# A change to a kernel

A Trainium2 kernel in raw Bass. Each change is traced through the code before it is run; then its result is given, and at the end why.

## The inputs

From the reference program:

~~~python
kernel_name = 'mk_decoder_postln_d1_seqx_r2_e0f250'
~~~

The reference program's inputs, by name, type and shape:

~~~text
x: float32 [8, 512, 512]
ctx_1024: float32 [8, 512, 512]
L0_attn_decay_logit: float32 [512]
L0_attn_W: float32 [512, 512]
L0_attn_b: float32 [512]
L0_attn_conv_w: float32 [512, 1, 5]
L0_attn_conv_b: float32 [512]
L0_xattn_igate_w: float32 [8, 1536]
L0_xattn_igate_b: float32 [8]
L0_xattn_fgate_w: float32 [8, 1536]
L0_xattn_fgate_b: float32 [8]
L0_xattn_ln_scale: float32 [512]
L0_ffn_r1_w: float32 [256, 518]
L0_ffn_r1_b: float32 [256]
L0_ffn_r2_w: float32 [32, 256]
L0_ffn_w_up: float32 [32, 2048, 512]
L0_ffn_w_down: float32 [32, 512, 1024]
L0_ffn_a_up: float32 [16, 256, 512]
L0_ffn_a_down: float32 [16, 512, 128]
~~~

## The kernel

This version passes the check below. Parts that the changes do not touch are left out, as marked.

~~~python
from contextlib import ExitStack
import concourse.bass as bass
from concourse import mybir
F32 = mybir.dt.float32
BF16 = mybir.dt.bfloat16
I32 = mybir.dt.int32
U32 = mybir.dt.uint32
ALU = mybir.AluOpType
ACT = mybir.ActivationFunctionType
AX = mybir.AxisListType
P = 128
NB, T, D = 8, 512, 512
C = D // P
TB = T // P
NT = NB * TB
TAPS, PAD = 5, 2
NH, DH = 8, 64
NE, NG = 32, 16
RH = D // 2
RM = RH // P
INTER, AINT = 1024, 128
J = INTER // P
CAP = int(1.25 * NB * T / NE)
CAP2 = CAP - P
NTOK = NB * T
NSTAT = 6
GATE = 40
VW = DH + 1
PVN = 96
LN_EPS, CELL_EPS, SPARSE, A_SCALE = 1e-5, 1e-6, 1e-6, 0.05
AFTER = [512, 896, 1152]
AFTERW = [384, 256, 128]
SCW = 1280
MAXBIT = 29
class Batch:
    def __init__(self, t, off):
        self.t, self.off, self.slot = t, off, off % 2
    def __add__(self, k):
        return Batch(self.t, self.off + k)
    def __sub__(self, k):
        return Batch(self.t, self.off - k)
    def line(self, per, k=0):
        fixed = self.off * per + k
        return fixed if isinstance(self.t, int) else self.t * per + fixed
    def landed(self, dmas=1):
        fixed = 16 * dmas * (self.off // 2 + 1)
        return fixed if isinstance(self.t, int) else self.t * (8 * dmas) + fixed
class Steps:
    def __init__(self, sem, names, lead=0):
        self.sem, self.names, self.lead, self.next = sem, names, lead, 0
        self.index = {n: i for i, n in enumerate(names)}
    def __call__(self, name):
        assert self.names[self.next] == name, (name, self.names[self.next])
        self.next = (self.next + 1) % len(self.names)
        return self.sem
    def at(self, name, b):
        per = len(self.names)
        return self.sem, b.line(per, self.lead * per + self.index[name] + 1)
    def start(self, eng):
        if self.lead:
            eng.sem_inc(self.sem, self.lead * len(self.names))
class Room:
    def __init__(self, arena, size, used=0):
        self.arena, self.size, self.used = arena, size, used
# ... lines 65 to 79 left out
def run_pipeline(eng, step):
    full = dict(a=True, s=True, r=True, x1=True, x2=True)
    step(Batch(0, 0), **full | dict(s=False, r=False))
    step(Batch(0, 1), **full | dict(r=False))
    with eng.Fori(0, (NB - 4) // 2) as i:
        t = i * 2
        for p in range(2):
            step(Batch(t, 2 + p), **full)
    step(Batch(0, NB - 2), **full | dict(x2=False))
    step(Batch(0, NB - 1), **full | dict(x1=False, x2=False))
    step(Batch(0, NB), **full | dict(a=False, x1=False, x2=False))
    step(Batch(0, NB + 1), **full | dict(a=False, s=False, x1=False, x2=False))
def run_experts(eng, expert):
    expert(Batch(0, 0), True, False)
    expert(Batch(0, 1), False, False)
    with eng.Fori(0, (NE - 4) // 2) as i:
        t = i * 2
        for p in range(2):
            expert(Batch(t, 2 + p), False, False)
    expert(Batch(0, NE - 2), False, False)
    expert(Batch(0, NE - 1), False, True)
def decoder_kernel(nc, xT_d, kT_d, v_d, decay_d, WT_d, b_d, cw_d, cb_d, wi_d, wf_d, ib_d, fb_d, ln_d,
                   r1x_d, r1s_d, r1b_d, r2_d, wup_d, wdn_d, aup_d, adn_d, out_d):
    x2_d = nc.dram_tensor("x2_rows", (NTOK + CAP, D), F32, kind="Internal").ap()
    acc_d = nc.dram_tensor("acc_rows", (NTOK + CAP, D), F32, kind="Internal").ap()
    ctx = ExitStack()
    with ctx:
        def sem(name):
            return ctx.enter_context(nc.semaphore(name))
        every = {e: [] for e in ("tensor", "vector", "scalar", "pool")}
        def steps(name, names, lead=3):
            p = Steps(sem(name), names, lead)
            every[name.split("_")[-1]].append(p)
            return p
        held = sem("held")
        def hold(eng):
            eng.sem_inc(held, 1)
        def start(eng, name):
            for p in every[name]:
                p.start(eng)
        ROOM = 51520
        arena = ctx.enter_context(nc.sbuf_tensor("arena", [P, ROOM], F32))
        keep_t = ctx.enter_context(nc.sbuf_tensor("keep", [P, 1684], F32))
        bank = [ctx.enter_context(nc.psum_tensor(f"bank{i}", [P, 512], F32)) for i in range(8)]
# ... lines 124 to 141 left out
        WT = room.take(C, D)
# ... lines 143 to 157 left out
        ST = room.take(C, T)
# ... lines 159 to 164 left out
        ND = 3
        Dm = [room.take(SCW) for _ in range(ND)]
        x2 = [room.take(TB, D) for _ in range(2)]
        x2T = room.take(C, T)
        hg = room.take(RM, T)
# ... lines 170 to 196 left out
        mvr = room.take(TB, 2)
        vr = room.take(2, TB)
        st6 = room.take(TB, NSTAT)
        junk = zeros.bitcast(BF16).rearrange("p (a d) -> p a d", a=TB)
        zeros = zeros[:, 0:D]
        lg = room.take(TB, NE)
        nmx = room.take(TB)
        pr = room.take(TB, NE)
        top8 = room.take(TB, 8)
        at8 = room.take(TB, 8, dt=U32)
        ex2 = room.take(TB, 2)
        oh0 = room.take(TB, NE)
        oh1 = room.take(TB, NE)
        wsum = room.take(TB)
        Wb = bank[0:2]
        Tb = bank[2]
        Sb = bank[3:5]
        Bb = bank[5]
        Pb = bank[6:8]
        ld_c = sem("ld_consts")
        ld_x = sem("ld_x")
        ld_k = sem("ld_k")
        ld_z = [sem(f"ld_kz{i}") for i in range(2)]
        ld_v = [sem(f"ld_v{i}") for i in range(2)]
        st_x2 = sem("st_x2")
        st_acc = sem("st_acc")
        st_dum = sem("st_dummy_rows")
        cs_v = steps("const_vector", ["zero", "misc", "dec1", "dec2", "gkv", "tap"], 0)
        cs_a = steps("const_scalar", ["dec"], 0)
        cs_p = steps("const_pool", ["ident0", "ident"] + [f"sel{q}" for q in range(4)] + ["iota"], 0)
        re_a = steps("ret_scalar", [x for c in range(C) for x in (f"u{c}", f"cv{c}")])
        re_v = steps("ret_vector", [x for c in range(C) for x in
                                    [f"scan{c}"] + [f"tap{k}_{c}" for k in range(TAPS - 1)]])
        re_t = steps("ret_tensor", [f"w{tb}" for tb in range(TB)])
        n1_a = steps("ln1_scalar", [f"raw{tb}" for tb in range(TB)])
        n1_v = steps("ln1_vector", [f"bn{tb}" for tb in range(TB)] + ["aggr"] + [f"out{tb}" for tb in range(TB)])
        n1_p = steps("ln1_pool", ["eps", "rstd"])
        qt_t = steps("qT_tensor", [f"t{tb}" for tb in range(TB)])
        qt_a = steps("qT_scalar", [f"q{tb}" for tb in range(TB)])
        ga_t = steps("gate_tensor", ["gates", "cols"])
        ga_a = steps("gate_scalar", ["ig", "fx", "exp", "log", "hi", "m0", "mid", "gcol", "ng", "en"])
        ga_v = steps("gate_vector", ["abs", "min", "logf", "cum", "g", "max", "neg", "r1", "lo"])
        bc_t = steps("max_tensor", [f"bc{h}" for h in range(NH)])
        at_t = steps("att_tensor", [f"s{h}_{i}" for h in range(NH) for i in range(3)])
        pv_t = steps("pv_tensor", [f"pv{h}" for h in range(NH)])
        at_a = steps("att_scalar", [x for h in range(NH) for x in (f"relu{h}", f"exp{h}")])
        at_p = steps("att_pool", [f"mask{h}" for h in range(NH)])
        at_v = steps("att_vector", [f"mul{h}_{i}" for h in range(NH) for i in range(3)])
        ev_v = steps("ev_vector", [x for h in range(NH) for x in (f"neg{h}", f"den{h}", f"eps{h}", f"rec{h}", f"out{h}")])
        l2_v = steps("ln2_vector", ["bn2", "aggr2", "scaled", "sum", "bn3", "aggr3"] +
# ... lines 247 to 254 left out
        b0 = Batch(0, 0)
        bl = Batch(0, NB - 1)
        xc = xT[:, :, PAD:PAD + T]
        room2 = Room(arena, ROOM)
# ... lines 259 to 278 left out
        emp = room2.take(2 * NE)
        off = room2.take(1)
        slot = room2.take(2, NT)
        shi = room2.take(2, NT)
# ... lines 283 to 301 left out
        Yb = bank[6:8]
        ld_wu = [sem(f"ld_wup{i}") for i in range(2)]
        ld_wd = [sem(f"ld_wdown{i}") for i in range(2)]
        ld_au = [sem(f"ld_aup{i}") for i in range(2)]
        ld_ad = [sem(f"ld_adown{i}") for i in range(2)]
        ld_g = [sem(f"gathered{i}") for i in range(2)]
        st_y = sem("scattered")
        NSEL = MAXBIT + 1
        se_v = steps("sel_vector", ["scT0", "scT1", "lo", "thr"] +
                     [x for i in range(NSEL) for x in (f"cmp{i}", f"bit{i}", f"lo{i}", f"thr{i}")] +
                     ["gt", "need", "off", "eqthr", "eq", "eqscan", "eqoff", "eqok", "eqsel", "sel", "scan",
                      "selbase", "masked", "posT0", "posT1", "oh0", "pr0", "s0", "oh1", "pr1", "s1",
                      "hi", "lo_", "hi2"], 0)
        se_p = steps("sel_pool", ["blk0", "blk1", "low1", "blk2", "blk3", "low2", "blk4", "blk5", "low3", "blk6",
                                  "blk7", "iotas"], 0)
        se_t = steps("sel_tensor", ["scT0", "scT1"] + [f"cnt{i}" for i in range(NSEL)] +
                     ["gtc", "eqo", "selo", "posT0", "posT1"], 0)
        li_v = steps("list_vector", [f"w{i}" for i in range(2 * NT)], 0)
        li_t = steps("list_tensor", [f"m{i}" for i in range(2 * NT)], 0)
        lf_v = steps("listfin_vector", ["tid", "w", "empty", "fill", "idx"], 0)
        up_t = steps("up_tensor", [f"up{j}" for j in range(J + 1)], 2)
        up_a = steps("up_scalar", [f"silu{j}" for j in range(J + 1)], 2)
        up_v = steps("up_vector", [f"mul{j}" for j in range(J + 1)], 2)
        xr_t = steps("rowsin_tensor", ["x0", "x1"], 2)
        xr_a = steps("rowsin_scalar", ["x0", "x1"], 2)
        dn_t = steps("down_tensor", ["d0", "d1"], 2)
        dn_a = steps("down_scalar", ["d0", "d1"], 2)
        yr_t = steps("rowsout_tensor", ["y0", "y1"], 2)
        yr_v = steps("rowsout_vector", ["y0", "y1"], 2)
        ig_p = steps("gatherindex_pool", ["copy"])
        is_p = steps("scatterindex_pool", ["copy"])
        ld_f = [sem(f"ld_fin{i}") for i in range(2)]
        st_f = [sem(f"st_fin{i}") for i in range(2)]
        fi_v = steps("fin_vector", ["bn", "aggr", "out"], 2)
        fi_p = steps("fin_pool", ["eps", "rstd"], 2)
        NCONST = 18
        block = ctx.enter_context(nc.Block())
        @block.sync
        def _(sp):
            sp.wait_ge(*cs_v.at("misc", b0))
            for dst, src in ((WT, WT_d), (wgq[:, :, 0:NH], wi_d[:, 0:C]), (wgk[:, :, 0:NH], wi_d[:, C:2 * C]),
                             (wgv[:, :, 0:NH], wi_d[:, 2 * C:]), (wgq[:, :, 32:GATE], wf_d[:, 0:C]),
                             (wgk[:, :, 32:GATE], wf_d[:, C:2 * C]), (wgv[:, :, 32:GATE], wf_d[:, 2 * C:]),
                             (gbias[0:NH], ib_d), (gbias[32:GATE], fb_d), (a_dec, decay_d), (cw, cw_d),
                             (cb, cb_d), (rb, b_d), (lns, ln_d.to_broadcast([P, D])), (r1x, r1x_d),
                             (r1s[0:NSTAT], r1s_d), (r1b, r1b_d), (r2, r2_d)):
                sp.dma_start(dst, src).then_inc(ld_c, 16)
            def load_x(b):
                sp.wait_ge(*re_v.at(f"tap{TAPS - 2}_{C - 1}", b - 1))
                sp.dma_start(xc, xT_d[b.line(1)]).then_inc(ld_x, 16)
            def load_context(b):
                sp.wait_ge(*ga_t.at("gates", b - 1))
                sp.dma_start(kT, kT_d[b.line(1)]).then_inc(ld_k, 16)
                sp.wait_ge(*pv_t.at(f"pv{NH - 1}", b - 2))
                for r in range(2):
                    half = slice(r * DH, (r + 1) * DH)
                    sp.dma_start(kz[b.slot][half, r], kT_d[b.line(1), half]).then_inc(ld_z[b.slot], 16)
                for tb in range(TB):
                    dst = va[b.slot][:, tb, 0:NH * VW].rearrange("p (h w) -> p h w", h=NH)[:, :, 0:DH]
                    sp.dma_start(dst, v_d[b.line(1), :, tb]).then_inc(ld_v[b.slot], 16)
            def store_x2(b):
                sp.wait_ge(*l2_v.at(f"out{TB - 1}", b))
                for rows, done in ((x2_d, st_x2), (acc_d, st_acc)):
                    dst = rows[0:NTOK].rearrange("(n a p) d -> n p a d", a=TB, p=P)[b.line(1)]
                    sp.dma_start(dst, x2[b.slot]).then_inc(done, 16)
            def step(n, a, s, r, x1, x2):
                if r:
                    store_x2(n - 2)
                if a:
                    load_context(n)
                if x2:
                    load_x(n + 2)
            load_x(b0)
            for rows in (x2_d, acc_d):
                sp.dma_start(rows[NTOK:NTOK + P], zeros).then_inc(st_dum, 16)
                sp.dma_start(rows[NTOK + P:], zeros[0:CAP2]).then_inc(st_dum, 16)
            load_x(b0 + 1)
            run_pipeline(sp, step)
            sp.wait_ge(*ro_v.at("save", bl))
            sp.wait_ge(*ro_t.at("lg", bl))
            sp.wait_ge(st_x2, 16 * NB)
            sp.wait_ge(st_acc, 16 * NB)
            def load_expert(e, pair):
                s = e.slot
                sp.wait_ge(*up_t.at(f"up{J - 1}", e - 2))
                sp.dma_start(wu[s], wup_d[e.line(1)]).then_inc(ld_wu[s], 16)
                sp.wait_ge(*up_t.at(f"up{J}", e - 2))
                sp.dma_start(au[s], aup_d[pair]).then_inc(ld_au[s], 16)
                sp.wait_ge(*dn_t.at("d1", e - 2))
                sp.dma_start(wd[s], wdn_d[e.line(1)]).then_inc(ld_wd[s], 16)
                sp.dma_start(ad[s], adn_d[pair]).then_inc(ld_ad[s], 16)
            for p in range(2):
                load_expert(Batch(0, p), 0)
            with sp.Fori(0, NE // 2 - 1) as i:
                t, pair = i * 2, i + 1
                for p in range(2):
                    load_expert(Batch(t, 2 + p), pair)
            def load_fin(b):
                src = acc_d[0:NTOK].rearrange("(n a p) d -> n p a d", a=TB, p=P)[b.line(1)]
                sp.dma_start(fin[b.slot], src).then_inc(ld_f[b.slot], 16)
            def store_fin(b):
                sp.wait_ge(*fi_v.at("out", b))
                dst = out_d[b.line(1)].rearrange("(a p) d -> p a d", p=P)
                sp.dma_start(dst, fin[b.slot]).then_inc(st_f[b.slot], 16)
            sp.wait_ge(st_y, 32 * NE)
            load_fin(Batch(0, 0))
            load_fin(Batch(0, 1))
            with sp.Fori(0, (NB - 2) // 2) as i:
                t = i * 2
                for p in range(2):
                    b = Batch(t, p)
                    store_fin(b)
                    sp.wait_ge(st_f[p], b.landed())
                    load_fin(b + 2)
            for p in range(2):
                store_fin(Batch(0, NB - 2 + p))
            for p in range(2):
                sp.wait_ge(st_f[p], Batch(0, NB - 2 + p).landed())
        @block.tensor
        def _(pe):
# ... lines 422 to 425 left out
            def broadcast_max(b, h):
                if h == 0:
                    pe.wait_ge(*ga_v.at("lo", b))
                    pe.wait_ge(*ga_a.at("mid", b))
                    pe.wait_ge(*at_a.at(f"exp{NH - 1}", b - 1))
                else:
                    pe.wait_ge(*at_a.at(f"exp{h - 1}", b))
                pe.matmul(Bb[:, :], sel[:, h, :], bfs[b.slot], start=True, stop=True).then_inc(bc_t(f"bc{h}"), 1)
# ... lines 434 to 447 left out
            def queries(b):
                for tb in range(TB):
                    w = Wb[tb % 2]
                    pe.wait_ge(*n1_v.at(f"out{tb}", b))
                    if tb >= 2:
                        pe.wait_ge(*qt_a.at(f"q{tb - 2}", b))
                    else:
                        pe.wait_ge(*ro_a.at(f"x{tb + 2}", b - 2))
                    for c in range(C):
                        m = pe.transpose(w[:, c * P:(c + 1) * P], x1[b.slot][:, tb, c * P:(c + 1) * P], ident)
                    m.then_inc(qt_t(f"t{tb}"), 1)
            def gates(b):
                pe.wait_ge(*qt_a.at(f"q{TB - 1}", b))
                pe.wait_ge(ld_k, b.line(16, 16))
                pe.wait_ge(*ga_a.at("gcol", b - 1))
                for c in range(C):
                    pe.matmul(Tb[0:GATE, :], wgq[:, c, :], qT[b.slot][:, c, :], start=(c == 0), stop=False)
                for c in range(C):
                    m = pe.matmul(Tb[0:GATE, :], wgk[:, c, :], kT[:, c, :], start=False, stop=(c == C - 1))
                m.then_inc(ga_t("gates"), 1)
            def gate_columns(b):
                pe.wait_ge(*ga_v.at("neg", b))
                pe.wait_ge(*ro_a.at("lg", b - 2))
                hold(pe)
                for tb in range(TB):
                    m = pe.transpose(Tb[:, tb * GATE:(tb + 1) * GATE], gm[0:GATE, tb * P:(tb + 1) * P],
                                     ident[0:GATE, 0:GATE])
                m.then_inc(ga_t("cols"), 1)
            def scores(b, h, chunks):
                if (h, chunks[0]) == (0, 0):
                    pe.wait_ge(ld_z[b.slot], b.landed(2))
                own = [(tb * P, P, tb, tb) for tb in range(TB)]
                rest = [(AFTER[tb] - AFTER[min(tb, 1)], AFTERW[tb], tb, tb + 1) for tb in range(TB - 1)]
# ... lines 481 to 491 left out
            def values(b, h):
                if h == 0:
                    pe.wait_ge(ld_v[b.slot], b.landed(TB))
                pe.wait_ge(*at_v.at(f"mul{h}_2", b))
                if h >= 2:
# ... lines 497 to 505 left out
            def router_in(b, before):
                for tb in range(TB):
# ... lines 508 to 516 left out
                    for c in range(C):
                        m = pe.transpose(w[:, c * P:(c + 1) * P], x2[b.slot][:, tb, c * P:(c + 1) * P], ident)
                    m.then_inc(ro_t(f"x{tb}"), 1)
            def router_stats(b, before):
                pe.wait_ge(*ro_v.at("stats", b))
                if before:
                    pe.wait_ge(*ga_a.at("fx", b + 2))
                else:
                    pe.wait_ge(*ga_a.at("gcol", bl))
                    pe.wait_ge(*ro_a.at("lg", b - 1))
                for tb in range(TB):
                    m = pe.transpose(Tb[0:NSTAT, tb * P:(tb + 1) * P], st6[:, tb, :], ident)
                m.then_inc(ro_t("st"), 1)
            def router_hidden(b, k, before):
                pe.wait_ge(*ro_a.at(f"x{TB - 1}", b))
                if before:
                    pe.wait_ge(*qt_a.at(f"q{k + 2}", b + 2))
                for c in range(C):
                    pe.matmul(Wb[k][:, :], r1x[:, c, k * P:(k + 1) * P], x2T[:, c, :], start=(c == 0), stop=False)
                pe.wait_ge(*ro_a.at("st", b))
                pe.matmul(Wb[k][:, :], r1s[:, k * P:(k + 1) * P], stT, start=False, stop=True)\
                    .then_inc(ro_t(f"h{k}"), 1)
            def router_logits(b):
                pe.wait_ge(*ro_a.at("h1", b))
                for tb in range(TB):
                    for k in range(RM):
                        m = pe.matmul(Tb[:, tb * NE:(tb + 1) * NE], hg[:, k, tb * P:(tb + 1) * P], r2[:, k, :],
                                      start=(k == 0), stop=(k == RM - 1))
                m.then_inc(ro_t("lg"), 1)
            def step(n, a, s, r, x1, x2):
                if s:
                    scores(n - 1, 0, (0, 1))
                for h in range(NH):
                    if s:
                        if h + 2 < NH:
                            broadcast_max(n - 1, h + 2)
                        scores(n - 1, h, (2,))
                        if h + 1 < NH:
                            scores(n - 1, h + 1, (0, 1))
                    if a:
                        if h in (1, 2):
                            retention(n, 2 * h - 2)
                            retention(n, 2 * h - 1)
                        if h == 4:
                            queries(n)
                            gates(n)
                    if r:
                        if h == 3:
                            router_in(n - 2, a)
                        if h == 5:
                            router_stats(n - 2, a)
                        if h in (5, 6):
                            router_hidden(n - 2, h - 5, a)
                        if h == 7:
                            router_logits(n - 2)
                    if a and h == 7:
                        gate_columns(n)
                    if s:
                        values(n - 1, h)
                if a:
                    broadcast_max(n, 0)
                    broadcast_max(n, 1)
# ... lines 579 to 602 left out
            def rows_in(e):
                pe.wait_ge(ld_g[e.slot], e.landed(2))
                for k in range(2):
                    pe.wait_ge(*xr_a.at(f"x{k}", e - 1))
                    for c in range(2):
                        ch = slice((2 * k + c) * P, (2 * k + c + 1) * P)
                        pe.transpose(Xb[k][:, c * CAP:c * CAP + P], xg[e.slot][:, 0, ch], ident)
                        m = pe.transpose(Xb[k][:, c * CAP + P:(c + 1) * CAP], xg[e.slot][0:CAP2, 1, ch],
                                         ident[0:CAP2, 0:CAP2])
                    m.then_inc(xr_t(f"x{k}"), 1)
            def up(e, j):
                if j == 0:
                    pe.wait_ge(ld_wu[e.slot], e.landed())
                    pe.wait_ge(*xr_a.at("x1", e))
                if j == J:
                    pe.wait_ge(ld_au[e.slot], e.landed())
                if j < 2:
                    pe.wait_ge(*up_v.at(f"mul{J - 1 + j}", e - 1))
# ... lines 621 to 629 left out
            def down(e):
                pe.wait_ge(ld_wd[e.slot], e.landed())
                pe.wait_ge(ld_ad[e.slot], e.landed())
                pe.wait_ge(*up_v.at(f"mul{J}", e))
                for k in range(2):
                    pe.wait_ge(*dn_a.at(f"d{k}", e - 1))
                    for c in range(2):
                        ch = slice((2 * k + c) * P, (2 * k + c + 1) * P)
                        for j in range(J + 1):
                            w = wd[e.slot][:, j, ch] if j < J else ad[e.slot][:, ch]
                            m = pe.matmul(Db[k][:, c * CAP:(c + 1) * CAP], w, hact[:, j, :], start=(j == 0), stop=(j == J))
                    m.then_inc(dn_t(f"d{k}"), 1)
            def rows_out(e):
                pe.wait_ge(*dn_a.at("d1", e))
                for k in range(2):
                    pe.wait_ge(*yr_v.at(f"y{k}", e - 1))
                    for c in range(C):
                        if k == 0:
                            m = pe.transpose(Yb[0][:, c * P:(c + 1) * P], yT[:, c, 0:P], ident)
                        else:
                            m = pe.transpose(Yb[1][0:CAP2, c * P:(c + 1) * P], yT[:, c, P:CAP], ident)
                    m.then_inc(yr_t(f"y{k}"), 1)
            def expert(e, first, last_):
                up(e, 0)
                if not first:
                    rows_out(e - 1)
                for j in range(1, J + 1):
                    up(e, j)
                if not last_:
                    rows_in(e + 1)
                down(e)
# ... lines 661 to 664 left out
        def _(act):
# ... lines 666 to 669 left out
            def inputs(b, c):
                if c == 0:
                    act.wait_ge(ld_x, b.line(16, 16))
                    act.wait_ge(*re_t.at(f"w{TB - 1}", b - 1))
                act.activation(ST[:, c, :], xc[:, c, :], ACT.Identity, scale=a_one[:, c:c + 1])\
                    .then_inc(re_a(f"u{c}"), 1)
                act.activation(cv[:, c, :], xc[:, c, :], ACT.Identity, scale=cw[:, c, PAD:PAD + 1],
                               bias=cb[:, c:c + 1]).then_inc(re_a(f"cv{c}"), 1)
            def raw_rows(b, tb):
                if tb == 0:
                    act.wait_ge(*l2_v.at("sum", b - 2))
                    act.wait_ge(*qt_t.at(f"t{TB - 1}", b - 2))
                act.wait_ge(*re_t.at(f"w{tb}", b))
                act.activation(x1[b.slot][:, tb, :], Wb[tb % 2][:, :], ACT.Copy).then_inc(n1_a(f"raw{tb}"), 1)
            def queries(b):
                act.wait_ge(*at_t.at(f"s{NH - 1}_2", b - 2))
                for tb in range(TB):
                    act.wait_ge(*qt_t.at(f"t{tb}", b))
                    act.activation(qT[b.slot][:, :, tb * P:(tb + 1) * P],
                                   Wb[tb % 2][:, :].rearrange("p (c t) -> p c t", c=C), ACT.Copy)\
                        .then_inc(qt_a(f"q{tb}"), 1)
            def gates_1(b):
                act.wait_ge(*ga_v.at("lo", b - 1))
                act.wait_ge(*ga_t.at("gates", b))
                act.activation(g_ig[0:NH], Tb[0:NH, :], ACT.Identity, bias=gbias[0:NH]).then_inc(ga_a("ig"), 1)
                act.activation(g_fx[0:NH], Tb[32:GATE, :], ACT.Identity, bias=gbias[32:GATE]).then_inc(ga_a("fx"), 1)
            def gates_2(b):
                act.wait_ge(*ga_v.at("abs", b))
                act.activation(g_ab[0:NH], g_ab[0:NH], ACT.Exp, scale=-1.0).then_inc(ga_a("exp"), 1)
                act.wait_ge(*ga_a.at("exp", b))
                act.activation(g_l[0:NH], g_ab[0:NH], ACT.Ln, bias=1.0).then_inc(ga_a("log"), 1)
            def gates_3(b):
                act.wait_ge(*ga_v.at("max", b))
                act.wait_ge(*bc_t.at(f"bc{NH - 1}", b - 2))
                act.activation(bfs[b.slot][0:NH], g_m[0:NH], ACT.Copy, scale=-1.0).then_inc(ga_a("hi"), 1)
                act.wait_ge(*ga_v.at("r1", b))
                act.activation(g_m0[0:NH], g_r[0:NH], ACT.Copy).then_inc(ga_a("m0"), 1)
                act.activation(bfs[b.slot][32:GATE], g_r[0:NH], ACT.Copy).then_inc(ga_a("mid"), 1)
            def gates_4(b):
                act.wait_ge(*ga_t.at("cols", b))
                act.wait_ge(*ev_v.at(f"den{NH - 1}", b - 2))
                act.wait_ge(*at_a.at(f"exp{NH - 1}", b - 2))
                act.activation(gcol[b.slot], Tb[:, 0:TB * GATE].rearrange("p (a g) -> p a g", a=TB), ACT.Copy)\
                    .then_inc(ga_a("gcol"), 1)
                act.wait_ge(*ga_a.at("gcol", b))
                act.activation(ng[b.slot], gcol[b.slot][:, :, 0:NH], ACT.Copy, scale=-1.0).then_inc(ga_a("ng"), 1)
                act.activation(en[b.slot], gcol[b.slot][:, :, 32:GATE], ACT.Exp).then_inc(ga_a("en"), 1)
# ... lines 717 to 735 left out
            def router_1(b):
                act.wait_ge(*ro_t.at("h1", b - 1))
                for tb in range(TB):
                    act.wait_ge(*ro_t.at(f"x{tb}", b))
                    act.activation(x2T[:, :, tb * P:(tb + 1) * P],
                                   Wb[tb % 2][:, :].rearrange("p (c t) -> p c t", c=C), ACT.Copy)\
                        .then_inc(ro_a(f"x{tb}"), 1)
            def router_stats(b):
                act.wait_ge(*ro_t.at("st", b))
                act.activation(stT[0:NSTAT], Tb[0:NSTAT, :], ACT.Copy).then_inc(ro_a("st"), 1)
            def router_2(b, k):
                act.wait_ge(*ro_t.at("lg", b - 1))
                act.wait_ge(*ro_t.at(f"h{k}", b))
                act.activation(hg[:, k, :], Wb[k][:, :], ACT.Gelu, bias=r1b[:, k:k + 1]).then_inc(ro_a(f"h{k}"), 1)
            def router_3(b):
                act.wait_ge(*ro_t.at("lg", b))
                act.wait_ge(*ro_v.at("lsub", b - 1))
                act.activation(lg, Tb[:, 0:TB * NE].rearrange("p (a e) -> p a e", a=TB), ACT.Copy)\
                    .then_inc(ro_a("lg"), 1)
            def router_4(b):
                act.wait_ge(*ro_v.at("lsub", b))
                act.activation(pr, pr, ACT.Exp).then_inc(ro_a("exp"), 1)
            def step(n, a, s, r, x1, x2):
                for h in range(NH):
                    if s and h + 2 < NH:
                        decays(n - 1, h + 2)
                    if a and h in (1, 2):
                        raw_rows(n, 2 * h - 2)
                        raw_rows(n, 2 * h - 1)
                    if r and h == 3:
                        router_1(n - 2)
                    if a and h == 4:
                        queries(n)
                        gates_1(n)
                    if r and h == 5:
                        router_stats(n - 2)
                    if a:
                        if h == 5:
                            gates_2(n)
                        if h == 6:
                            gates_3(n)
                    if r and h in (5, 6):
                        router_2(n - 2, h - 5)
                    if h >= NH - C and x1:
                        inputs(n + 1, h - (NH - C))
                    if r and h == 7:
                        router_3(n - 2)
                if r:
                    router_4(n - 2)
                if a:
                    gates_4(n)
                    decays(n, 0)
                    decays(n, 1)
# ... lines 789 to 791 left out
            def rows_in(e):
                act.wait_ge(*up_t.at(f"up{J}", e - 1))
                for k in range(2):
                    act.wait_ge(*xr_t.at(f"x{k}", e))
                    act.activation(xeT[:, 2 * k:2 * k + 2, :],
                                   Xb[k][:, 0:2 * CAP].rearrange("p (c t) -> p c t", c=2), ACT.Copy)\
                        .then_inc(xr_a(f"x{k}"), 1)
# ... lines 799 to 818 left out
        def _(dve):
# ... lines 820 to 843 left out
            def retained(b, c):
                dve.wait_ge(*re_a.at(f"u{c}", b))
                dve.tensor_tensor_scan(ST[:, c, :], a_dec[:, c:c + 1].to_broadcast([P, T]), ST[:, c, :], 0.0,
                                       ALU.mult, ALU.add).then_inc(re_v(f"scan{c}"), 1)
                dve.wait_ge(*re_a.at(f"cv{c}", b))
                for i, k in enumerate(k for k in range(TAPS) if k != PAD):
                    if i:
                        dve.wait_ge(*re_v.at(f"tap{i - 1}_{c}", b))
                    dve.scalar_tensor_tensor(cv[:, c, :], xT[:, c, k:k + T], cw[:, c, k:k + 1], cv[:, c, :],
                                             ALU.mult, ALU.add).then_inc(re_v(f"tap{i}_{c}"), 1)
            def norm1_stats(b, tb):
                if tb == 0:
                    dve.wait_ge(*n1_v.at(f"out{TB - 1}", b - 1))
                dve.wait_ge(*n1_a.at(f"raw{tb}", b))
                dve.bn_stats(bn1[:, tb, :], x1[b.slot][:, tb, :]).then_inc(n1_v(f"bn{tb}"), 1)
            def norm1(b):
                dve.wait_ge(*n1_v.at(f"bn{TB - 1}", b))
                hold(dve)
                for tb in range(TB):
                    m = dve.bn_aggr(mv1[:, tb, :], bn1[:, tb, :])
                m.then_inc(n1_v("aggr"), 1)
            def norm1_out(b):
                dve.wait_ge(*n1_p.at("rstd", b))
                for tb in range(TB):
                    dve.tensor_scalar(x1[b.slot][:, tb, :], x1[b.slot][:, tb, :], mv1[:, tb, 0:1], rs1[:, tb:tb + 1],
                                      ALU.subtract, ALU.mult).then_inc(n1_v(f"out{tb}"), 1)
            def weigh(b, h):
                dve.wait_ge(*at_p.at(f"mask{h}", b))
                for i, (at, n) in enumerate(((0, 512), (512, 384), (896, 384))):
                    dve.wait_ge(*at_t.at(f"s{h}_{i}", b))
                    d = Dm[h % ND][:, at:at + n]
                    dve.scalar_tensor_tensor(d, Sb[(3 * h + i) % 2][:, 0:n], DH ** -0.5, d, ALU.mult, ALU.mult)\
                        .then_inc(at_v(f"mul{h}_{i}"), 1)
            def head_out(b, h):
                pv = Pb[h % 2][:, 0:TB * PVN].rearrange("p (a w) -> p a w", a=TB)
                dve.wait_ge(*pv_t.at(f"pv{h}", b))
                if h == 0:
                    dve.wait_ge(*ga_a.at("en", b))
                    dve.wait_ge(*ro_t.at(f"x{TB - 1}", b - 2))
                    dve.wait_ge(*ro_v.at("stats", b - 2))
                    if b.off >= 2:
                        dve.wait_ge(st_x2, b.line(16, -16))
                        dve.wait_ge(st_acc, b.line(16, -16))
                if h:
                    dve.wait_ge(*ev_v.at(f"out{h - 1}", b))
                else:
                    dve.wait_ge(*ev_v.at(f"out{NH - 1}", b - 1))
                dve.scalar_tensor_tensor(den, pv[:, :, DH], -1.0, en[b.slot][:, :, h], ALU.mult, ALU.max)\
                    .then_inc(ev_v(f"neg{h}"), 1)
                dve.wait_ge(*ev_v.at(f"neg{h}", b))
                dve.tensor_tensor(den, pv[:, :, DH], den, ALU.max).then_inc(ev_v(f"den{h}"), 1)
                dve.wait_ge(*ev_v.at(f"den{h}", b))
                dve.tensor_scalar(den, den, CELL_EPS, None, ALU.add).then_inc(ev_v(f"eps{h}"), 1)
                dve.wait_ge(*ev_v.at(f"eps{h}", b))
                dve.reciprocal(den, den).then_inc(ev_v(f"rec{h}"), 1)
                dve.wait_ge(*ev_v.at(f"rec{h}", b))
                dve.tensor_tensor(x2[b.slot][:, :, h * DH:(h + 1) * DH], pv[:, :, 0:DH],
                                  den.unsqueeze(2).to_broadcast([P, TB, DH]), ALU.mult).then_inc(ev_v(f"out{h}"), 1)
            def norm2_stats(b):
                dve.wait_ge(*l2_v.at(f"out{TB - 1}", b - 1))
                dve.wait_ge(*ev_v.at(f"out{NH - 1}", b))
                for tb in range(TB):
                    m = dve.bn_stats(bn2[:, tb, :], x2[b.slot][:, tb, :])
                m.then_inc(l2_v("bn2"), 1)
                dve.wait_ge(*l2_v.at("bn2", b))
                hold(dve)
                for tb in range(TB):
# ... lines 911 to 913 left out
                for tb in range(TB):
                    m = dve.scalar_tensor_tensor(x2[b.slot][:, tb, :], x2[b.slot][:, tb, :], mv2[:, tb, 0:1], lns, ALU.subtract, ALU.mult)
                m.then_inc(l2_v("scaled"), 1)
            def norm3_stats(b):
                dve.wait_ge(*l2_v.at("scaled", b))
                dve.wait_ge(*l2_p.at("rstd2", b))
                for tb in range(TB):
                    m = dve.scalar_tensor_tensor(x2[b.slot][:, tb, :], x2[b.slot][:, tb, :], rs2[:, tb:tb + 1], x1[b.slot][:, tb, :],
                                                 ALU.mult, ALU.add)
                m.then_inc(l2_v("sum"), 1)
                dve.wait_ge(*l2_v.at("sum", b))
                for tb in range(TB):
                    m = dve.bn_stats(bn3[:, tb, :], x2[b.slot][:, tb, :])
                m.then_inc(l2_v("bn3"), 1)
                dve.wait_ge(*l2_v.at("bn3", b))
# ... lines 929 to 932 left out
            def norm3_out(b):
                dve.wait_ge(*l2_p.at("rstd3", b))
                for tb in range(TB):
                    dve.tensor_scalar(x2[b.slot][:, tb, :], x2[b.slot][:, tb, :], mv3[:, tb, 0:1], rs3[:, tb:tb + 1],
                                      ALU.subtract, ALU.mult).then_inc(l2_v(f"out{tb}"), 1)
            def gates_1(b):
                dve.wait_ge(*ga_a.at("fx", b))
                dve.scalar_tensor_tensor(g_ab[0:NH], g_fx[0:NH], -1.0, g_fx[0:NH], ALU.mult, ALU.max).then_inc(ga_v("abs"), 1)
                dve.tensor_scalar(g_mn[0:NH], g_fx[0:NH], 0.0, None, ALU.min).then_inc(ga_v("min"), 1)
# ... lines 942 to 956 left out
            def gates_3(b):
                dve.wait_ge(*ga_a.at("hi", b))
                dve.scalar_tensor_tensor(g_r[0:NH], g_m[0:NH], -1.0, bfs[b.slot][0:NH], ALU.mult, ALU.subtract)\
                    .then_inc(ga_v("r1"), 1)
            def gates_4(b):
                dve.wait_ge(*ga_a.at("m0", b))
                dve.tensor_tensor(bfs[b.slot][64:64 + NH], g_r[0:NH], g_m0[0:NH], ALU.subtract).then_inc(ga_v("lo"), 1)
            def router_stats(b, part):
                if part == 0:
                    dve.wait_ge(*l2_v.at(f"out{TB - 1}", b))
                    dve.wait_ge(*ro_t.at("st", b - 1))
                    for tb in range(TB):
                        m = dve.bn_stats(bnr[:, tb, :], x2[b.slot][:, tb, :])
                    m.then_inc(ro_v("bn"), 1)
                    dve.wait_ge(*ro_v.at("bn", b))
# ... lines 972 to 975 left out
                if part == 1:
# ... lines 977 to 982 left out
                    dve.tensor_scalar(vr[:, 0, :], mvr[:, :, 1], D / (D - 1.0), None, ALU.mult).then_inc(ro_v("vars"), 1)
                    dve.tensor_reduce(st6[:, :, 2], x2[b.slot], AX.X, ALU.min)
                if part == 2:
                    dve.tensor_reduce(st6[:, :, 3], x2[b.slot], AX.X, ALU.max)
                if part == 3:
                    dve.wait_ge(st_dum, 64)
                    for tb in range(TB):
                        m = dve.tensor_scalar(junk[:, tb, :], x2[b.slot][:, tb, :], -SPARSE, None, ALU.is_gt)
                    m.then_inc(ro_v("above"), 1)
                    dve.wait_ge(*ro_v.at("above", b))
                    for tb in range(TB):
                        m = dve.scalar_tensor_tensor(junk[:, tb, :], x2[b.slot][:, tb, :], SPARSE, junk[:, tb, :], ALU.is_lt,
                                                     ALU.mult, accum_out=nz[:, tb:tb + 1])
                    m.then_inc(ro_v("cnt"), 1)
# ... lines 997 to 1002 left out
            def softmax_1(b):
                dve.wait_ge(*ro_a.at("lg", b))
                dve.wait_ge(*ro_v.at("save", b - 1))
                dve.tensor_reduce(nmx, lg, AX.X, ALU.max).then_inc(ro_v("lmax"), 1)
                dve.wait_ge(*ro_v.at("lmax", b))
                dve.tensor_tensor(pr, lg, nmx.unsqueeze(2).to_broadcast([P, TB, NE]), ALU.subtract)\
                    .then_inc(ro_v("lsub"), 1)
            def softmax_2(b):
                dve.wait_ge(*ro_a.at("exp", b))
                dve.tensor_reduce(wsum, pr, AX.X, ALU.add).then_inc(ro_v("lsum"), 1)
                dve.wait_ge(*ro_v.at("lsum", b))
                dve.reciprocal(wsum, wsum).then_inc(ro_v("lrec"), 1)
                dve.wait_ge(*ro_v.at("lrec", b))
                dve.tensor_tensor(pr, pr, wsum.unsqueeze(2).to_broadcast([P, TB, NE]), ALU.mult)\
                    .then_inc(ro_v("prob"), 1)
                dve.wait_ge(*ro_v.at("prob", b))
# ... lines 1019 to 1045 left out
            def tiles_of(ap, b):
                return ap.rearrange("p (n a) e -> p n a e", a=TB)[:, b.line(1)]
            def step(n, a, s, r, x1, x2):
                for h in range(NH):
                    if s:
                        weigh(n - 1, h)
                        if h:
                            head_out(n - 1, h - 1)
                    if r:
                        if h == 0:
                            norm2_stats(n - 2)
                        if h == 1:
                            norm3_stats(n - 2)
                        if h == 2:
                            norm3_out(n - 2)
                            router_stats(n - 2, 0)
                    if a and h in (2, 3):
                        norm1_stats(n, 2 * h - 4)
                        norm1_stats(n, 2 * h - 3)
                    if a and h == 3:
                        norm1(n)
                    if r and h == 3:
                        router_stats(n - 2, 1)
                    if a and h == 3:
                        norm1_out(n)
                    if r and h == 4:
                        router_stats(n - 2, 2)
                        router_stats(n - 2, 3)
                    if a:
                        if h == 5:
                            gates_1(n)
                        if h == 6:
                            gates_2(n)
                        if h == 7:
                            gates_3(n)
                    if h > NH - C and x1:
                        retained(n + 1, h - (NH - C) - 1)
                    if a and h == 7:
                        gates_4(n)
                if r:
                    softmax_1(n - 2)
                if s:
                    head_out(n - 1, NH - 1)
                if x1:
                    retained(n + 1, C - 1)
                if r:
                    softmax_2(n - 2)
                    top_two(n - 2)
# ... lines 1094 to 1119 left out
            dve.tensor_scalar(need, Tb[:, 0:1], -1.0, float(CAP), ALU.mult, ALU.add).then_inc(se_v("need"), 1)
            dve.tensor_scalar(off, thf, 0.0, 2.0, ALU.is_equal, ALU.mult).then_inc(se_v("off"), 1)
            dve.wait_ge(*se_v.at("off", b0))
            dve.tensor_tensor(off, off, thf, ALU.add).then_inc(se_v("eqthr"), 1)
            dve.wait_ge(*se_v.at("eqthr", b0))
            dve.tensor_scalar(eq, scT, off, None, ALU.is_equal).then_inc(se_v("eq"), 1)
            dve.wait_ge(*se_v.at("eq", b0))
            def flat(ap):
                return ap.rearrange("p a b -> p (a b)")
# ... lines 1129 to 1144 left out
            for half in range(2):
                dve.wait_ge(*se_t.at(f"posT{half}", b0))
                dst = posT.rearrange("p (g k) e -> p k g e", g=4)[:, half * 4:half * 4 + 4]
                dve.tensor_copy(dst, Wb[half][:, :].rearrange("p (k g e) -> p k g e", k=4, g=4))\
                    .then_inc(se_v(f"posT{half}"), 1)
            io = iota_e.unsqueeze(1).to_broadcast([P, NT, NE])
# ... lines 1151 to 1184 left out
            def rows_out(e):
                dve.wait_ge(*is_p.at("copy", e - 1))
                w = w_l.rearrange("p (e k) -> p e k", k=2)[:, e.line(1)]
                dve.wait_ge(*yr_t.at("y0", e))
                dve.tensor_scalar(yy[e.slot][:, 0, :], Yb[0][:, :], w[:, 0:1], None, ALU.mult).then_inc(yr_v("y0"), 1)
                dve.wait_ge(*yr_t.at("y1", e))
                dve.tensor_scalar(yy[e.slot][0:CAP2, 1, :], Yb[1][0:CAP2, :], w[0:CAP2, 1:2], None, ALU.mult)\
                    .then_inc(yr_v("y1"), 1)
# ... lines 1193 to 1207 left out
            rows_out(Batch(0, NE - 1))
            with dve.Fori(0, (NB) // 2) as i:
                t = i * 2
                for p in range(2):
                    b = Batch(t, p)
                    dve.wait_ge(*fi_v.at("out", b - 1))
                    dve.wait_ge(ld_f[p], b.landed())
                    for tb in range(TB):
                        m = dve.bn_stats(ln_st[:, tb, :], fin[p][:, tb, :])
# ... lines 1217 to 1228 left out
        def _(pool):
            start(pool, "pool")
            pool.wait_ge(*cs_v.at("misc", b0))
            def select(ap, pattern, base_, mult, op, fill, done):
                pool.affine_select(out=ap, in_=ap, pattern=pattern, compare_op=op, fill=fill, base=base_,
                                   channel_multiplier=mult).then_inc(done, 1)
            pool.memset(ident, 0.0).then_inc(cs_p("ident0"), 1)
            pool.wait_ge(*cs_p.at("ident0", b0))
# ... lines 1237 to 1241 left out
            pool.iota(iota_e, pattern=[[1, NE]], base=0, channel_multiplier=0,
                      allow_small_or_imprecise_dtypes=True).then_inc(cs_p("iota"), 1)
            def power(var, rs, eps, done_eps, wait_eps, done):
                hold(pool)
                pool.tensor_scalar(rs, var, eps, None, ALU.add).then_inc(done_eps, 1)
                pool.wait_ge(*wait_eps)
                pool.tensor_tensor(rs, rs, negh, ALU.pow).then_inc(done, 1)
            def mask(b, h):
                pool.wait_ge(*at_a.at(f"exp{h}", b))
                hold(pool)
                d = Dm[h % ND][:, 0:TB * P].rearrange("p (a s) -> p a s", a=TB)
                m = pool.affine_select(out=d, in_=d, pattern=[[0, TB], [1, P]], compare_op=ALU.is_ge, fill=0.0, base=0,
                                       channel_multiplier=-1)
                m.then_inc(at_p(f"mask{h}"), 1)
            def step(n, a, s, r, x1, x2):
                for h in range(NH):
                    if r and h == 0:
                        pool.wait_ge(*l2_v.at("aggr2", n - 2))
                        power(mv2[:, :, 1], rs2, LN_EPS, l2_p("eps2"), l2_p.at("eps2", n - 2), l2_p("rstd2"))
                    if r and h == 1:
                        pool.wait_ge(*l2_v.at("aggr3", n - 2))
                        power(mv3[:, :, 1], rs3, LN_EPS, l2_p("eps3"), l2_p.at("eps3", n - 2), l2_p("rstd3"))
                    if a and h == 3:
                        pool.wait_ge(*n1_v.at("aggr", n))
                        power(mv1[:, :, 1], rs1, LN_EPS, n1_p("eps"), n1_p.at("eps", n), n1_p("rstd"))
                    if r and h == 3:
                        pool.wait_ge(*ro_v.at("vars", n - 2))
                        pool.tensor_tensor(vr[:, 0, :], vr[:, 0, :], posh, ALU.pow).then_inc(ro_p("std"), 1)
                        pool.tensor_tensor(vr[:, 1, :], vr[:, 1, :], posh, ALU.pow).then_inc(ro_p("l2"), 1)
                    if s and h + 2 < NH:
                        mask(n - 1, h + 2)
                if a:
                    mask(n, 0)
                    mask(n, 1)
            run_pipeline(pool, step)
            pool.wait_ge(*ro_v.at("save", bl))
            pool.wait_ge(*ro_t.at("lg", bl))
            pool.wait_ge(st_x2, 16 * NB)
            pool.wait_ge(st_acc, 16 * NB)
            pool.memset(blk, 0.0)
            pool.memset(low, 0.0).then_inc(se_p("blk0"), 1)
            for i, d in enumerate((0, -1, 1, -2, 2, -3, 3)):
                pool.wait_ge(*se_p.at(f"blk{i}", b0))
                if d < 0:
                    select(low, [[-1, P]], -32 * d, 1, ALU.not_equal, 1.0, se_p(f"low{-d}"))
                select(blk, [[-1, P]], -32 * d, 1, ALU.not_equal, 1.0, se_p(f"blk{i + 1}"))
            pool.iota(iota_l, pattern=[[1, P]], base=1, channel_multiplier=0, allow_small_or_imprecise_dtypes=True)
            pool.iota(iota_h, pattern=[[1, 2 * NE]], base=0, channel_multiplier=0, allow_small_or_imprecise_dtypes=True)
            pool.iota(tid, pattern=[[P, NT]], base=1, channel_multiplier=1, allow_small_or_imprecise_dtypes=True)
            pool.iota(iota_s.rearrange("p (e k) -> p e k", k=2), pattern=[[0, NE], [P, 2]], base=NTOK + 1,
                      channel_multiplier=1, allow_small_or_imprecise_dtypes=True).then_inc(se_p("iotas"), 1)
            def columns(e, ix, done):
                pool.tensor_copy(ix[e.slot], idx_l.rearrange("p (e k) -> p e k", k=2)[:, e.line(1)]).then_inc(done, 1)
            def gather(e):
                pool.wait_ge(*xr_t.at("x1", e - 2))
                columns(e, idx_g, ig_p("copy"))
                pool.wait_ge(*ig_p.at("copy", e))
                hold(pool)
                for k, n in enumerate((P, CAP2)):
                    pool.indirect_dma_start(out=xg[e.slot][0:n, k, :], out_offset=None, in_=x2_d,
                                            in_offset=bass.IndirectOffsetOnAxis(ap=idx_g[e.slot][0:n, k:k + 1], axis=0))\
                        .then_inc(ld_g[e.slot], 16)
            def scatter(e):
                if e.off:
                    pool.wait_ge(st_y, e.line(32))
                columns(e, idx_s, is_p("copy"))
                pool.wait_ge(*is_p.at("copy", e))
                pool.wait_ge(*yr_v.at("y1", e))
                hold(pool)
                for k, n in enumerate((P, CAP2)):
                    pool.indirect_dma_start(out=acc_d,
                                            out_offset=bass.IndirectOffsetOnAxis(ap=idx_s[e.slot][0:n, k:k + 1], axis=0),
                                            in_=yy[e.slot][0:n, k, :], in_offset=None, compute_op=ALU.add)\
                        .then_inc(st_y, 16)
# ... lines 1316 to 1327 left out
            for p in range(2):
                scatter(Batch(0, NE - 2 + p))
            with pool.Fori(0, (NB) // 2) as i:
                t = i * 2
                for p in range(2):
# ... lines 1333 to 1335 left out
def kernel(**inputs):
# ... lines 1337 to 1340 left out
    def chunks(a):
        a = a.reshape(a.shape[:-2] + (a.shape[-2] // P, P, a.shape[-1]))
        return np.swapaxes(a, -3, -2)
    def column(a):
        return a.reshape(-1, P).T
    arrays = {
        "xT": chunks(np.swapaxes(g["x"], 1, 2)),
        "kT": chunks(np.swapaxes(g["ctx_1024"], 1, 2)),
        "v": np.swapaxes(g["ctx_1024"].reshape(NB, TB, P, NH, DH), 1, 2),
        "decay": column(g["attn_decay_logit"]),
        "WT": chunks(g["attn_W"].T),
# ... lines 1352 to 1370 left out
    for name, a in arrays.items():
        a = np.ascontiguousarray(a)
        feed[f"in_{name}"] = a
        args.append(nc.dram_tensor(f"in_{name}", a.shape, mybir.dt.from_np(a.dtype), kind="ExternalInput").ap())
    out = nc.dram_tensor("out", (NB, T, D), F32, kind="ExternalOutput")
# ... lines 1376 to 1379 left out
~~~

## The check

Each version is built for the chip and then run in the instruction-level simulator with its race detector on. The run must end, and the outputs must be finite and agree with the reference within bounds. A version can fail by a data race, a semaphore race, a deadlock, NaN or inf, wrong values, a read of memory that it has not written, or a refusal by the build. The simulator fills memory that was never written with NaN and refuses most reads of bytes that still belong to an earlier tile.

## Change 1, to the kernel above

~~~diff
--- before.py
+++ after.py
@@ -218,8 +218,8 @@
         ld_k = sem("ld_k")
         ld_z = [sem(f"ld_kz{i}") for i in range(2)]
         ld_v = [sem(f"ld_v{i}") for i in range(2)]
-        st_x2 = sem("st_x2")
-        st_acc = sem("st_acc")
+        st_x2 = [sem(f"st_x2_{i}") for i in range(2)]
+        st_acc = [sem(f"st_acc{i}") for i in range(2)]
         st_dum = sem("st_dummy_rows")
         cs_v = steps("const_vector", ["zero", "misc", "dec1", "dec2", "gkv", "tap"], 0)
         cs_a = steps("const_scalar", ["dec"], 0)
@@ -338,6 +338,8 @@
         block = ctx.enter_context(nc.Block())
         @block.sync
         def _(sp):
+            for done in st_x2 + st_acc:
+                sp.sem_inc(done, 16)
             sp.wait_ge(*cs_v.at("misc", b0))
             for dst, src in ((WT, WT_d), (wgq[:, :, 0:NH], wi_d[:, 0:C]), (wgk[:, :, 0:NH], wi_d[:, C:2 * C]),
                              (wgv[:, :, 0:NH], wi_d[:, 2 * C:]), (wgq[:, :, 32:GATE], wf_d[:, 0:C]),
@@ -363,12 +365,12 @@
                 sp.wait_ge(*l2_v.at(f"out{TB - 1}", b))
                 for rows, done in ((x2_d, st_x2), (acc_d, st_acc)):
                     dst = rows[0:NTOK].rearrange("(n a p) d -> n p a d", a=TB, p=P)[b.line(1)]
-                    sp.dma_start(dst, x2[b.slot]).then_inc(done, 16)
+                    sp.dma_start(dst, x2[b.slot]).then_inc(done[b.slot], 16)
             def step(n, a, s, r, x1, x2):
+                if a:
+                    load_context(n)
                 if r:
                     store_x2(n - 2)
-                if a:
-                    load_context(n)
                 if x2:
                     load_x(n + 2)
             load_x(b0)
@@ -379,8 +381,8 @@
             run_pipeline(sp, step)
             sp.wait_ge(*ro_v.at("save", bl))
             sp.wait_ge(*ro_t.at("lg", bl))
-            sp.wait_ge(st_x2, 16 * NB)
-            sp.wait_ge(st_acc, 16 * NB)
+            for done in st_x2 + st_acc:
+                sp.wait_ge(done, 16 * NB // 2 + 16)
             def load_expert(e, pair):
                 s = e.slot
                 sp.wait_ge(*up_t.at(f"up{J - 1}", e - 2))
@@ -881,9 +883,8 @@
                     dve.wait_ge(*ga_a.at("en", b))
                     dve.wait_ge(*ro_t.at(f"x{TB - 1}", b - 2))
                     dve.wait_ge(*ro_v.at("stats", b - 2))
-                    if b.off >= 2:
-                        dve.wait_ge(st_x2, b.line(16, -16))
-                        dve.wait_ge(st_acc, b.line(16, -16))
+                    dve.wait_ge(st_x2[b.slot], b.landed())
+                    dve.wait_ge(st_acc[b.slot], b.landed())
                 if h:
                     dve.wait_ge(*ev_v.at(f"out{h - 1}", b))
                 else:
@@ -1276,8 +1277,8 @@
             run_pipeline(pool, step)
             pool.wait_ge(*ro_v.at("save", bl))
             pool.wait_ge(*ro_t.at("lg", bl))
-            pool.wait_ge(st_x2, 16 * NB)
-            pool.wait_ge(st_acc, 16 * NB)
+            for done in st_x2 + st_acc:
+                pool.wait_ge(done, 16 * NB // 2 + 16)
             pool.memset(blk, 0.0)
             pool.memset(low, 0.0).then_inc(se_p("blk0"), 1)
             for i, d in enumerate((0, -1, 1, -2, 2, -3, 3)):
~~~

### Trace

1. The diff, in order.
   - `st_x2` and `st_acc` become lists of two semaphores, one per x2 slot.
   - Sync adds `sp.sem_inc(done, 16)` on all four at the start of its block.
   - `store_x2` increments `done[b.slot]`.
   - Sync's `step` puts `load_context(n)` (kT, kz, va) ahead of `store_x2(n - 2)`.
   - Sync's final waits become `16 * NB // 2 + 16` on four semaphores.
   - `head_out` drops `if b.off >= 2` and waits `b.landed()` on its slot's two semaphores.
   - Pool's final waits change as Sync's do.

2. Names and legality. `st_x2[b.slot]` takes a Python int, because `self.slot = off % 2`, and t is always even in the loops, so slot is batch parity. `done` in Sync's outer scope does not leak: `store_x2` binds its own `done`, and Pool's `select`, `power` and `columns` take `done` as a parameter. Every printed use of the two names is converted. Two more semaphores stay below the 256 on the core, of which some are reserved. Register wait values of the form `t * 8 + fixed` are already used on the Vector engine in the final norm, `ld_f[p], b.landed()`.

3. Values of the new wait. `landed()` is 16·(off//2+1) plus 8t.
   - b=0: 16, met by the lead alone; no earlier store used slot 0.
   - b=1 (loop, t=0, off=1): 16, met by the lead.
   - b=2 (t=0, off=2): 32, lead plus store 0.
   - b=3 (t=2, off=1): 16+16=32, lead plus store 1.
   - b=4 (t=2, off=2): 32+16=48, lead plus stores 0 and 2.
   - b=5 (off=5): 48, lead plus stores 1 and 3.
   - b=6 and b=7: 64, lead plus three stores.
   
   Each equals exactly the store of b-2 in that slot, so the writer of `x2[b.slot]` is always held behind the DMA that reads it.

4. What does the swap of the two Sync calls take away? In the old code `if b.off >= 2` skips b=3, since its off is 1 in the loop. The only link between store 1 and the write of batch 3 was indirect: store 1 was issued before `load_context(3)` on Sync, and head_out(3,0) descends from that load. After the swap the loads precede the store, so this link is gone. Does any x2 writer remain unprotected? `head_out(b, 0)` is the first writer of the slot, and all of `norm2_stats`, `norm3_stats` and `norm3_out` write later for the same batch on the Vector engine. Step 3 puts an explicit completion wait before that first writer for every b, both for the x2_d copy and the acc_d copy. The removed link is replaced by the stronger one.

5. Do the earlier loads overwrite something still read? `load_context(n)` waits `gates` of n-1 before writing kT; the printed gate matmuls are kT's printed readers. It waits `pv7` of n-2 before `kz[slot]` and `va[slot]`. PE issues all scores of n-2 before `values(n-2, 7)`, and the Trainium skill's TensorE page says matmuls complete in program order, so the kz and va readers are finished. None of these waits depended on the store's wait on `out3`. The swap leaves the loads safe.

6. Can two loads mix on one load semaphore? ld_k for n is issued after `gates(n-1)`, which itself waited for ld_k up to n-1. ld_z and ld_v of slot n wait on pv7 of n-2, behind PE's waits for both. Increments of successive batches stay separated.

7. Can the new order lock? At Sync step n, `load_context(n)` needs gates(n-1) and pv7(n-2), both in PE step n-1. `store_x2(n-2)` then needs `out3(n-2)`, in Vector step n at h=2. Vector step n at h=1 calls head_out(n-1, 0), which needs store n-3, issued in Sync step n-1. It also needs kz and va of n-1, loaded in Sync step n-1. `load_x(n+1)` closing Sync step n-1 needs the taps of batch n, which Vector finishes at the end of step n-1.
   - n=2: store 0 needs out3(0); head_out(1,0) needs only the lead.
   - n=4: head_out(3,0) needs store 1, from Sync step 3.
   - n=8 and n=9: a is False, so stores 6 and 7 run alone.
   
   Every edge points to an earlier or equal step with the producer first; no cycle exists.

8. Can different increments meet the same wait? The value 16 at b=0 could also be reached by store 0 if the lead came late. Sync issues `sem_inc` first in its own program, ahead of any store, and store 0 descends from head_out(0), which is behind the wait. For 32 at b=2, store 2 cannot have started, because it needs out3(2), which follows the wait. So at most one store per slot semaphore is outstanding, which also honours the DMA page's warning about two in-flight DMAs on one semaphore.

9. Is the lead itself acceptable? The Trainium skill's DMA page says to dedicate one semaphore and that it "must be 0 at first DMA use", and to wait on multiples of 16. Here the first store meets a value of 16, put there by Sync. The counting arithmetic is unaffected: each DMA adds 16 to it, and all waits are multiples of 16. Whether the builder or simulator enforces that sentence is not stated and no printed line settles it. It remains the only open doubt.

10. Final waits. `16 * NB // 2 + 16` is 64+16=80. Each slot gets four stores, so each semaphore ends at 16+64=80. Sync and Pool each wait for all four, so gathers from x2_d, accumulates into acc_d and the arena reuse by expert loads follow every store. The totals agree.

11. Dummy rows. `st_dum` still reaches 64 from four DMAs, and the Vector wait of 64 before `junk` overwrites `zeros` is untouched. This is unaffected.

12. Weighing. The riskiest access is the Vector write of `x2[1]` at b=3, which loses its ordering through the load queue; it is closed by `dve.wait_ge(st_x2[b.slot], b.landed())` and its st_acc twin, at 32. The preloaded DMA semaphore is a residual risk of a refusal or semaphore report. The forecast is that the version passes.

Verdict before the run: it passes the check (chance of passing: 84 in 100).

### Result

The version passed the check.

## Why change 1 passed

A near version failed with a data race:

~~~text
RaceCondition: Single-core race (core 0)
WRITE(arena) without proper synchronization with prior op READ(arena) that updates st_x2_1 to 16, but this WRITE only waited on st_x2_1 >= 0. The prior op is SDMA packets on HWDGE queue of SP (qSPDynamicHW) engines 0,1,2,3,4,5,6,7,8,9,10,11,12,13,14,15 (#57 on engine 0).
Prior Instruction I-214 :  SP DMACopy out=[dt.float32@x2_rows_set:R[SP_tmp_212][[512, 128], [65536, 4], [1, 512]], R64[SP_bcreg1_lo:SP_bcreg1_hi]] in=[dt.float32@arena_set+39664:[[51520, 128], [512, 4], [1, 512]], R64[SP_bcreg1_lo:SP_bcreg1_hi]] queue=qSPDynamicHW mode=Copy oob_is_err=True cce_op=AluOpType.bypass single_packet=False ant_dge_precooked=True  update:S[st_x2_1]+=16
[cut]
~~~

From that version to this one:

~~~diff
--- before.py
+++ after.py
@@ -339,4 +339,6 @@
         @block.sync
         def _(sp):
+            for done in st_x2 + st_acc:
+                sp.sem_inc(done, 16)
             sp.wait_ge(*cs_v.at("misc", b0))
             for dst, src in ((WT, WT_d), (wgq[:, :, 0:NH], wi_d[:, 0:C]), (wgk[:, :, 0:NH], wi_d[:, C:2 * C]),
@@ -381,5 +383,5 @@
             sp.wait_ge(*ro_t.at("lg", bl))
             for done in st_x2 + st_acc:
-                sp.wait_ge(done, 16 * NB // 2)
+                sp.wait_ge(done, 16 * NB // 2 + 16)
             def load_expert(e, pair):
                 s = e.slot
@@ -882,7 +884,6 @@
                     dve.wait_ge(*ro_t.at(f"x{TB - 1}", b - 2))
                     dve.wait_ge(*ro_v.at("stats", b - 2))
-                    if b.off >= 2:
-                        dve.wait_ge(st_x2[b.slot], (b - 2).landed())
-                        dve.wait_ge(st_acc[b.slot], (b - 2).landed())
+                    dve.wait_ge(st_x2[b.slot], b.landed())
+                    dve.wait_ge(st_acc[b.slot], b.landed())
                 if h:
                     dve.wait_ge(*ev_v.at(f"out{h - 1}", b))
@@ -1278,5 +1279,5 @@
             pool.wait_ge(*ro_t.at("lg", bl))
             for done in st_x2 + st_acc:
-                pool.wait_ge(done, 16 * NB // 2)
+                pool.wait_ge(done, 16 * NB // 2 + 16)
             pool.memset(blk, 0.0)
             pool.memset(low, 0.0).then_inc(se_p("blk0"), 1)
~~~

The tightest place is the Vector engine's write of batch 3 into `x2[1]`. In the loop that batch is `Batch(2, 1)`, so the Python test `if b.off >= 2` is false and its store waits are never emitted. The kernel before the change has the same gap. There, `store_x2(1)` stood ahead of `load_context(3)` on the same SP queue, and the batch 3 gates that lead to `head_out` wait on `ld_k`. That queue order is likely what protected the write, since the DMA page makes a semaphore increment land after every earlier write of that SDMA engine. The change moves the loads ahead of the store, so this link is gone.

The near version kept the guard. Its message reports a store that brings `st_x2_1` to 16, and a write that "only waited on st_x2_1 >= 0". The store is likely batch 1's and the write likely batch 3's.

The passing version waits without a guard: `dve.wait_ge(st_x2[b.slot], b.landed())`. Batch 3 needs 16·(0+1)+8·2 = 32, which is the lead of 16 plus store 1. `sp.sem_inc(done, 16)` lets batches 0 and 1, which have no earlier store in their slot, meet their 16.

The deciding rule comes from the code and the message: the slot's writer must be ordered after the completion of the DMA that reads it, by a wait on that DMA's semaphore or, as likely before the change, through a wait on a later load of the same queue that runs on the same SDMA engines.

The trace in hindsight. Steps 3 and 4 decided it: step 4 saw that `off` is 1 for batch 3 and that the swap removes its indirect order, and step 3 gave the replacing wait as 32. Recounted, the waits are 16, 16, 32, 32, 48, 48, 64, 64 for batches 0 to 7, and the final total is 64 + 16 = 80. The result settles, for the simulator and the build only and only for these stores on Sync's queue, step 9's doubt about a DMA semaphore that starts at 16. The DMA page's sentence that it "must be 0 at first DMA use" still stands against the lead on a chip, not run. Steps 3 and 4 rested on printed lines; step 5 rested in part on left-out ones, since the matmuls that read `kz` and `va` are not printed.

To carry over. When a change reorders DMAs on a queue, list which buffer writes relied on that order, and check that a Python guard on a loop offset, such as `b.off >= 2`, does not drop the explicit completion wait for later trips of the loop.
